# A change to a kernel

A Trainium2 kernel in Tile. Each change is traced through the code before it is run; then its result is given, and at the end why.

## The inputs

From the reference program:

~~~python
kernel_name = 'mk_decoder_preln_d1_seqx_r4_2af991'
~~~

The reference program's inputs, by name, type and shape:

~~~text
x: float32 [4, 512, 512]
ctx_2048: float32 [4, 64, 512]
L0_attn_Wq: float32 [2048, 512]
L0_attn_Wk: float32 [2048, 512]
L0_attn_Wv: float32 [2048, 512]
L0_attn_Wa: float32 [16, 512]
L0_attn_Wb: float32 [16, 512]
L0_attn_Wg: float32 [2048, 512]
L0_attn_Wo: float32 [512, 2048]
L0_attn_cw_q: float32 [2048, 4]
L0_attn_cb_q: float32 [2048]
L0_attn_cw_k: float32 [2048, 4]
L0_attn_cb_k: float32 [2048]
L0_attn_cw_v: float32 [2048, 4]
L0_attn_cb_v: float32 [2048]
L0_attn_A_log: float32 [16]
L0_attn_dt_bias: float32 [16]
L0_attn_norm_w: float32 [2048]
L0_xattn_Wq: float32 [512, 512]
L0_xattn_bq: float32 [512]
L0_xattn_Wkv: float32 [512, 1024]
L0_xattn_bkv: float32 [1024]
L0_xattn_Wp: float32 [512, 512]
L0_xattn_bp: float32 [512]
L0_ffn_ln1_w: float32 [512]
L0_ffn_ln2_w: float32 [512]
L0_ffn_wq: float32 [512, 2048]
L0_ffn_wk: float32 [512, 512]
L0_ffn_wv: float32 [512, 512]
L0_ffn_wo: float32 [2048, 512]
L0_ffn_qnorm_w: float32 [2048]
L0_ffn_knorm_w: float32 [512]
L0_ffn_router_w: float32 [512, 8]
L0_ffn_router_bias: float32 [8]
L0_ffn_wg: float32 [8, 512, 256]
L0_ffn_wu: float32 [8, 512, 256]
L0_ffn_wd: float32 [8, 256, 512]
~~~

## The kernel

This version passes the check below. Parts that the changes do not touch are left out, as marked.

~~~python
from contextlib import ExitStack
import numpy as np
import concourse.bass as bass
import concourse.tile as tile
from concourse import mybir
from concourse._compat import with_exitstack
F32 = mybir.dt.float32
AF = mybir.ActivationFunctionType
ALU = mybir.AluOpType
AX = mybir.AxisListType
PSUM = bass.MemoryType.PSUM
DRAM = bass.MemoryType.DRAM
P = 128
B, S, D = 4, 512, 512
NT = B * S // P
TB = S // P
KD = D // P
H1 = 16
HG = 2
NHG = H1 // HG
VD = H1 * P
M = 256
H2, HD2 = 16, 32
MAGIC = 1.5 * 2.0**23
H3, KV3, RD = 16, 4, 64
# ... lines 26 to 28 left out
C_ID, C_CAUSAL, C_ROPE, C_RANK, N_TAB = 0, 1, 2, 6, 7
def _tables():
    ta, t = np.zeros((P, N_TAB_A, P), np.float32), np.zeros((P, N_TAB, P), np.float32)
    r, c = np.arange(P)[:, None], np.arange(P)[None, :]
# ... lines 33 to 36 left out
    ta[:, C_INV : C_INV + 8] = np.eye(32, dtype=np.float32).reshape(1, 8, P)
    ta[:, C_ID4 : C_ID4 + 4] = (r == c)[:, None, :]
    t[:, C_CAUSAL] = np.where(c <= r, 0.0, MASKED)
    inv = (np.float32(1.0) / np.float32(1e6) ** (np.arange(0, RD, 2, dtype=np.float32) / np.float32(RD))).astype(np.float32)
    ang = (np.arange(S, dtype=np.float32)[:, None] * inv[None, :]).astype(np.float32)
    cos, sin = np.cos(ang), np.sin(ang)
    rope = np.concatenate([cos, cos, -sin, sin], axis=1).reshape(TB, P, P)
    t[:, C_ROPE : C_ROPE + TB] = rope.transpose(1, 0, 2)
    t[:, C_RANK, :NE] = np.arange(NE, 0, -1)
    return ta, t
def row(ap, shape):
    return ap.partition_broadcast(shape[0])
@with_exitstack
def decoder(ctx: ExitStack, tc: tile.TileContext, a: dict, out: bass.AP):
    nc = tc.nc
    x_t = a["x"].rearrange("(i p) d -> p i d", p=P)
    out_t = out.rearrange("(i p) d -> p i d", p=P)
    const = ctx.enter_context(tc.tile_pool(name="const", bufs=1))
    tab = const.tile([P, N_TAB, P], F32, name="tab")
    nc.sync.dma_start(tab, a["tables"])
    ident = tab[:, C_ID, :]
    mhalf = const.tile([P, 64], F32, name="mhalf")
    nc.vector.memset(mhalf, -0.5)
    def over(ap, n):
        return ap.unsqueeze(1).to_broadcast([P, n, ap.shape[1]])
    def along(ap, n):
        return ap.unsqueeze(2).to_broadcast([P, ap.shape[1], n])
    def rsqrt(dst, src, pool, add=0.0, mul=1.0):
        n = src.shape[1]
        t = pool.tile([P, 64], F32, name="rsq")
        nc.vector.tensor_scalar(t[:, :n], src, mul, add, ALU.mult, ALU.add)
        nc.gpsimd.tensor_tensor(dst, t[:, :n], mhalf[:, :n], ALU.pow)
    def layernorm(dst, src, pool):
        n = src.shape[1]
        mv = pool.tile([P, 4, 2], F32, name="ln_mv")
        for i in range(n):
            st = pool.tile([P, 6], F32, name="ln_st")
            nc.vector.bn_stats(st, src[:, i, :])
            nc.vector.bn_aggr(mv[:, i, :], st)
        rs = pool.tile([P, 4], F32, name="ln_rs")
# ... lines 77 to 82 stand in the diff
        keep = st.enter_context(tc.tile_pool(name="a_keep", bufs=1))
        wp = st.enter_context(tc.tile_pool(name="a_w", bufs=1))
        seq = st.enter_context(tc.tile_pool(name="a_seq", bufs=2))
        live = st.enter_context(tc.tile_pool(name="a_live", bufs=6))
        w2 = st.enter_context(tc.tile_pool(name="a_2", bufs=2))
        small = st.enter_context(tc.tile_pool(name="a_small", bufs=4))
        p_b = st.enter_context(tc.tile_pool(name="a_pb", bufs=4, space=PSUM))
        p_s = st.enter_context(tc.tile_pool(name="a_ps", bufs=2, space=PSUM))
        p_o = st.enter_context(tc.tile_pool(name="a_po", bufs=1, space=PSUM))
        tab_a = keep.tile([P, C_INV, P], F32, name="tab_a")
        nc.sync.dma_start(tab_a, a["a_tables"][:, 0:C_INV, :])
        up, ones1 = tab_a[:, C_UP, :], tab_a[:, C_ONE, 0:1]
        id4 = tab_a[:, C_ID4 : C_ID4 + 4, :].rearrange("p a b -> p (a b)")
        pp = keep.tile([P, 256], F32, name="pp")
        nc.sync.dma_start(pp, a["a_chan"])
        cw = pp[:, 0:192].rearrange("p (m h j) -> p m h j", m=3, h=H1)
        cb = pp[:, 192:240].rearrange("p (m h) -> p m h", m=3)
        nw = pp[:, 240:256]
        wab = keep.tile([P, KD, 32], F32, name="wab")
        nc.sync.dma_start(wab, a["a_wab"])
        dtb = keep.tile([P, H1], F32, name="dtb")
        nc.sync.dma_start(dtb, row(a["a_dt"], [P, H1]))
        alog = keep.tile([P, H1], F32, name="alog")
        nc.sync.dma_start(alog, row(a["a_alog"], [P, H1]))
        nc.scalar.activation(alog, alog, AF.Exp)
# ... lines 108 to 110 left out
        at_d = [dram.tile([HG * TB, CH], F32, name=f"at_d{n}") for n in range(SLOTS)]
        inv_d = [[dram.tile([HG * TB, CH], F32, name=f"{k}_d{n}") for k in "tx"] for n in range(2)]
        g_d = dram.tile([B, 2, H1 * TB, P], F32, name="g_d")
        r_d = [dram.tile([HG * TB, P], F32, name=f"r_d{n}") for n in range(SLOTS)]
        with tc.tile_pool(name="a_zero", bufs=1) as zp:
            zero = zp.tile([P, CH // P], F32, name="zero")
            nc.gpsimd.memset(zero, 0.0)
            for t in inv_d:
                for d in t:
                    nc.sync.dma_start(d.rearrange("c (p x) -> p c x", p=P), over(zero, HG * TB))
        elim = [keep.tile([2 * HG * TB * 4] + s, F32, name=n) for n, s in (("iA", [32, 32]), ("iT", [32, 32]), ("iW", [256]))]
        Yd = [keep.tile([P, TB, 64], F32, name=f"Y{n}") for n in range(2)]
# ... lines 123 to 131 left out
        def scale(dst, src, by, p):
            for c in range(TB):
                nc.scalar.activation(dst[:, c, :], src[:, c, :], AF.Identity, scale=by[:, p * TB + c : p * TB + c + 1])
        seqs = {}
        def prologue(b):
            x = []
            for c in range(TB):
                t = w2.tile([P, D], F32, name="x_in")
                nc.sync.dma_start(t, x_t[:, b * TB + c, :])
                x.append(t)
                if c % 2:
                    yield
                layernorm(t.unsqueeze(1), t.unsqueeze(1), small)
                if c == 0:
                    xnT = seq.tile([P, KD, S], F32, name="xnT")
                tp = p_b.tile([P, KD, P], F32, name="pb")
                for kd in range(KD):
                    nc.tensor.transpose(tp[:, kd, :], t[:, kd * P : (kd + 1) * P], ident)
                nc.scalar.copy(xnT[:, :, c * P : (c + 1) * P], tp)
                yield
            pab = p_b.tile([P, TB, 32], F32, name="pb")
            for c in range(TB):
                for kd in range(KD):
                    nc.tensor.matmul(pab[:, c, :], xnT[:, kd, c * P : (c + 1) * P], wab[:, kd, :], start=kd == 0, stop=kd == KD - 1)
            g_a, lg, beta, gam, ngam, gend, gall = (seq.tile([P, H1, TB], F32, name=n) for n in ("g_a", "lg", "beta", "gam", "ngam", "gend", "gall"))
            nc.scalar.activation(beta, pab[:, :, 16:32].rearrange("p i h -> p h i"), AF.Sigmoid)
            nc.vector.tensor_tensor(g_a, pab[:, :, 0:16].rearrange("p i h -> p h i"), along(dtb, TB), ALU.add)
# ... lines 159 to 178 left out
            pg = p_b.tile([P, 3, H1 * TB], F32, name="pb")
# ... lines 180 to 199 left out
            tp = p_b.tile([H1 * TB, 2, P], F32, name="pb")
# ... lines 201 to 217 left out
        def conv(b, hg, p, m, wt, dst):
            h = hg * HG + p
            xnT = seqs[b][0]
            pj = p_b.tile([P, S], F32, name="pb")
# ... lines 222 to 239 left out
        def stage1(m):
# ... lines 241 to 243 left out
            wk, wq = weights.pop((m, 1)), weights.pop((m, 0))
            def rows(n):
# ... lines 246 to 252 left out
            kT, kt = [], []
            ss = small.tile([P, HG * TB], F32, name="ss", bufs=2)
            for p in range(HG):
                t = live.tile([P, S], F32, name="kT")
# ... lines 257 to 261 left out
                tp = p_b.tile([P, TB, P], F32, name="pb")
# ... lines 263 to 286 left out
            for p in range(HG):
                scale(em[p], em[p], ee, p)
                pk = p_b.tile([P, TB, P], F32, name="pb")
# ... lines 290 to 292 left out
                at = w2.tile([P, TB, P], F32, name="at")
# ... lines 294 to 299 left out
            for p in range(HG):
# ... lines 301 to 309 left out
                pq = p_b.tile([P, TB, P], F32, name="pb")
# ... lines 311 to 318 left out
            pss = p_b.tile([P, HG * TB], F32, name="pb")
# ... lines 320 to 322 left out
            rq = small.tile([P, HG * TB], F32, name="rq", bufs=3)
# ... lines 324 to 369 left out
                x = w2.tile([P, TB, P], F32, name="X", bufs=4)
# ... lines 371 to 376 left out
        def stage2_values(m):
            b, hg = divmod(m, NHG)
            nr, rq = keys[m][4:]
            wv, wg = weights.pop((m, 2)), weights.pop((m, 3))
            tp = p_b.tile([HG * TB, P], F32, name="pb")
# ... lines 382 to 385 left out
            v_, gs = [], []
# ... lines 387 to 389 left out
                tp = p_b.tile([P, TB, P], F32, name="pb")
# ... lines 391 to 398 left out
                g = w2.tile([P, S], F32, name="gs", bufs=3)
# ... lines 400 to 408 left out
        def stage3(m):
            b, hg = divmod(m, NHG)
            xnT, beta, gam, ngam, gend, gall = seqs[b]
            kT, kd_, qg, pt, _, _ = keys.pop(m)
            Ts, Xs, ats = inverses.pop(m)
            v_, gs = pairs.pop(m)
            for p in range(HG):
                py = p_b.tile([P, TB, 64], F32, name="pb")
# ... lines 417 to 422 left out
                pt_ = p_b.tile([P, TB, 32], F32, name="pb")
                for c in range(TB):
                    nc.tensor.matmul(pt_[0:32, c, :], Xs[p][:, c, 32:64], Yd[p][:, c, 0:32], start=True, stop=True)
                px = p_b.tile([P, TB, 64], F32, name="pb")
# ... lines 427 to 434 left out
                py = p_b.tile([P, TB, 64], F32, name="pb")
# ... lines 436 to 442 left out
                px = p_b.tile([P, TB, 64], F32, name="pb")
# ... lines 444 to 454 left out
            po = [p_o.tile([P, TB, P], F32, name=f"po{p}") for p in range(HG)]
            for c in range(TB):
                cs = slice(c * P, (c + 1) * P)
                rs = []
                for p in range(HG):
# ... lines 460 to 463 left out
                    pk = p_s.tile([P, P], F32, name="ps")
                    nc.tensor.matmul(pk, kT[p][:, cs], st_[p], start=True, stop=True)
                    r = small.tile([P, P], F32, name="r", bufs=3)
                    nc.vector.scalar_tensor_tensor(r, pk, ngam[:, h, c : c + 1], v_[p][:, c, :], ALU.mult, ALU.add)
                    rs.append(r)
# ... lines 469 to 471 left out
                for p in range(HG):
                    pu = p_s.tile([P, P], F32, name="ps")
                    nc.tensor.matmul(pu, Xs[p][:, c, :], rs[p], start=True, stop=True)
                    u = small.tile([P, P], F32, name="u", bufs=4)
                    nc.scalar.copy(u, pu)
                    us.append(u)
                yield
                nst = list(st_)
                for p in range(HG):
                    h = hg * HG + p
                    if c < TB - 1:
                        pn = p_s.tile([P, P], F32, name="ps")
                        nc.tensor.matmul(pn, kd_[p][:, c, :], us[p], start=True, stop=True)
                        s_ = small.tile([P, P], F32, name="state", bufs=4)
                        if c == 0:
                            nc.scalar.copy(s_, pn)
# ... lines 488 to 490 left out
                for p in range(HG):
                    nc.tensor.matmul(po[p][:, c, :], us[p], pt[p][:, c, :], start=True, stop=c == 0)
                    if c > 0:
                        nc.tensor.matmul(po[p][:, c, :], st_[p], qg[p][:, cs], start=False, stop=True)
# ... lines 495 to 497 left out
            if hg == 0:
                acc[b] = w2.tile([P, S], F32, name="acc", bufs=1)
            for p in range(HG):
                o_ = w2.tile([P, S], F32, name="og", bufs=2)
                nc.vector.scalar_tensor_tensor(o_, chunks(po[p]), nw[:, hg * HG + p : hg * HG + p + 1], gs[p], ALU.mult, ALU.mult)
                og.append(o_)
            for p in range(HG):
                sq = w2.tile([P, S], F32, name="cv", bufs=5)
                nc.vector.tensor_tensor(sq, chunks(po[p]), rb[p], ALU.mult)
# ... lines 507 to 513 left out
        def output(m):
            b, hg = divmod(m, NHG)
            og = outs.pop(m)
            wot = wp.tile([P, HG, D], F32, name="wot", bufs=2)
            nc.sync.dma_start(wot, a["a_wo"][hg])
            for c in range(TB):
                pw = p_b.tile([P, D], F32, name="pb")
                for p in range(HG):
                    nc.tensor.matmul(pw, og[p][:, c * P : (c + 1) * P], wot[:, p, :], start=p == 0, stop=p == HG - 1)
                if hg == 0:
                    xa[c] = w2.tile([P, D], F32, name="xa", bufs=4)
                    nc.vector.tensor_copy(xa[c], pw)
                else:
                    nc.vector.tensor_tensor(xa[c], pw, xa[c], ALU.add)
                yield
            if hg == NHG - 1:
                pq = p_b.tile([P, TB], F32, name="pb")
                for c in range(TB):
                    nc.tensor.matmul(pq[:, c : c + 1], acc[b][:, c * P : (c + 1) * P], ones1, start=True, stop=True)
                rs = small.tile([P, TB], F32, name="a_rs")
                rsqrt(rs, pq, small, add=1e-6, mul=1.0 / VD)
                yield
                for c in range(TB):
                    xr = w2.tile([P, D], F32, name="x_in")
                    nc.sync.dma_start(xr, x_t[:, b * TB + c, :])
# ... lines 539 to 557 stand in the diff
        run(turns((stage2_inverse(0), 2), (stage1(1), 1)), stage2_values(0))
        for m in range(NP):
            rest = []
            if m:
                rest.append((output(m - 1), 1))
            if m + 2 < NP:
                if (m + 2) % NHG == 0:
                    assert (m + 2) // NHG in seqs
                rest.append((stage1(m + 2), 2))
            if m + 1 < NP:
                rest.append((stage2_values(m + 1), 1))
                rest.append((stage2_inverse(m + 1), 2))
            if (m + 4) % NHG == 0 and (m + 4) // NHG < B:
                rest.append((prologue((m + 4) // NHG), 1))
            rest = turns(*rest)
            for _ in stage3(m):
# ... lines 574 to 623 stand in the diff
            s = small.tile([P, H2], F32, name="fq_s")
            r = small.tile([P, H2], F32, name="fq_r")
            v = src.rearrange("p (n w) -> p n w", n=n)
            o = dst.rearrange("p (n w) -> p n w", n=n)
            nc.vector.tensor_reduce(s[:, :n], v, AX.X, ALU.max, apply_absolute_value=True)
            nc.vector.tensor_scalar(s[:, :n], s[:, :n], 1.0 / 127.0, 1e-8, ALU.mult, ALU.max)
            nc.vector.reciprocal(r[:, :n], s[:, :n])
            nc.vector.tensor_tensor(o, v, along(r[:, :n], width), ALU.mult)
            nc.vector.tensor_scalar(dst, dst, MAGIC, MAGIC, ALU.add, ALU.subtract)
            nc.vector.tensor_scalar(dst, dst, 127.0, -127.0, ALU.min, ALU.max)
            nc.gpsimd.tensor_tensor(o, o, along(s[:, :n], width), ALU.mult)
        ctxT = w1.tile([P, KD, M], F32, name="ctxT")
# ... lines 636 to 645 stand in the diff
            nc.vector.tensor_tensor(k, pk, bk, ALU.add)
# ... lines 647 to 655 stand in the diff
            nc.vector.tensor_scalar(v[:, :M], pv[:, :M], bv[:, c : c + 1], None, ALU.add)
            vq = w2.tile([P, D], F32, name="qq")
            quantised(vq[:, :M], v[:, :M], 1, M)
# ... lines 659 to 749 stand in the diff
            nc.scalar.activation(junk, src, AF.Square, accum_out=ss)
            r = small.tile([P, 1], F32, name="rms_r")
# ... lines 752 to 866 stand in the diff
        small = st.enter_context(tc.tile_pool(name="d_small", bufs=4))
        p_b = st.enter_context(tc.tile_pool(name="d_pb", bufs=2, space=PSUM))
        p_o = st.enter_context(tc.tile_pool(name="d_po", bufs=3, space=PSUM))
        ln2 = keep.tile([P, D], F32, name="ln2")
        nc.sync.dma_start(ln2, row(a["d_ln2"], [P, D]))
        rw = keep.tile([P, KD, NE], F32, name="rw")
        nc.sync.dma_start(rw, a["d_rw"].rearrange("(k p) e -> p k e", p=P))
        rb = keep.tile([P, NE], F32, name="rb")
        nc.sync.dma_start(rb, row(a["d_rb"], [P, NE]))
        def expert(e):
            wg = w2.tile([P, KD, NI], F32, name="wg")
            nc.sync.dma_start(wg, a["d_wg"][e].rearrange("(k p) c -> p k c", p=P))
            wu = w2.tile([P, KD, NI], F32, name="wu")
            nc.sync.dma_start(wu, a["d_wu"][e].rearrange("(k p) c -> p k c", p=P))
# ... lines 881 to 886 stand in the diff
        ss = keep.tile([P, NT], F32, name="ss")
        for i in range(NT):
            junk = w2.tile([P, D], F32, name="junk")
            nc.scalar.activation(junk, xs[:, i, :], AF.Square, accum_out=ss[:, i : i + 1])
        rr = keep.tile([P, NT], F32, name="rr")
        rsqrt(rr, ss, small, add=1e-6, mul=1.0 / D)
        for i in range(NT):
            h = w2.tile([P, D], F32, name="h")
            nc.vector.scalar_tensor_tensor(h, xs[:, i, :], rr[:, i : i + 1], ln2, ALU.mult, ALU.mult)
            tp = p_b.tile([P, KD, P], F32, name="pb")
            for kd in range(KD):
                nc.tensor.transpose(tp[:, kd, :], h[:, kd * P : (kd + 1) * P], ident)
            nc.scalar.copy(hT[:, :, i * P : (i + 1) * P], tp)
            for kd in range(KD):
                nc.tensor.matmul(plog[:, i, :], hT[:, kd, i * P : (i + 1) * P], rw[:, kd, :], start=kd == 0, stop=kd == KD - 1)
            x2 = w2.tile([P, D], F32, name="x2")
            nc.sync.dma_start(x2, x2d[i])
            nc.gpsimd.tensor_tensor(xs[:, i, :], xs[:, i, :], x2, ALU.add)
        sig = keep.tile([P, NT, NE], F32, name="sig")
        nc.scalar.activation(sig, plog, AF.Sigmoid)
        key = keep.tile([P, NT, NE], F32, name="key")
        nc.vector.tensor_tensor(key, sig, over(rb, NT), ALU.add)
        comb = keep.tile([P, NT, NE], F32, name="comb")
        hot = keep.tile([P, NT, NE], F32, name="hot")
        m = keep.tile([P, NT], F32, name="m")
        for n in range(2):
            nc.vector.tensor_reduce(m, key, AX.X, ALU.max)
            nc.vector.tensor_tensor(hot, key, along(m, NE), ALU.is_equal)
            nc.vector.tensor_tensor(hot, hot, over(tab[:, C_RANK, 0:NE], NT), ALU.mult)
            nc.vector.tensor_reduce(m, hot, AX.X, ALU.max)
            nc.vector.tensor_tensor(hot, hot, along(m, NE), ALU.is_equal)
# ... lines 918 to 923 left out
        nc.vector.tensor_reduce(m, comb, AX.X, ALU.add)
        nc.vector.reciprocal(m, m)
        nc.vector.tensor_tensor(comb, comb, along(m, NE), ALU.mult)
        for e in range(NE):
# ... lines 928 to 930 left out
            for b in range(B):
                act = w2.tile([P, NI // P, S], F32, name="act")
                for ic in range(NI // P):
                    pg, pu = (p_b.tile([P, S], F32, name=n) for n in ("pg", "pu"))
                    for w, pp_ in ((wg, pg), (wu, pu)):
                        for kd in range(KD):
                            nc.tensor.matmul(pp_, w[:, kd, ic * P : (ic + 1) * P], hT[:, kd, b * S : (b + 1) * S], start=kd == 0, stop=kd == KD - 1)
                    sg = w2.tile([P, S], F32, name="sg")
# ... lines 939 to 941 left out
                for c in range(TB):
                    i = b * TB + c
                    po = p_o.tile([P, D], F32, name="po", bufs=1)
                    for ic in range(NI // P):
                        nc.tensor.matmul(po, act[:, ic, c * P : (c + 1) * P], wd[:, ic, :], start=ic == 0, stop=ic == NI // P - 1)
                    nc.vector.scalar_tensor_tensor(xs[:, i, :], po, comb[:, i, e : e + 1], xs[:, i, :], ALU.mult, ALU.add)
                    if e == NE - 1:
                        nc.sync.dma_start(out_t[:, i, :], xs[:, i, :])
_OUT = (B, S, D)
def _layouts(i):
    def A(v):
        return np.ascontiguousarray(np.asarray(v))
    ta, t = _tables()
    d = {"tables": t, "a_tables": ta, "x": A(i["x"]).reshape(B * S, D)}
    w = np.stack([A(i[f"L0_attn_W{c}"]) for c in "qkvg"])
    d["a_w"] = A(w.reshape(4, NHG, HG * P, KD, P).transpose(1, 4, 0, 3, 2))
    d["a_wo"] = A(A(i["L0_attn_Wo"]).T.reshape(NHG, HG, P, D).transpose(0, 2, 1, 3))
    ab = np.concatenate([A(i["L0_attn_Wa"]), A(i["L0_attn_Wb"])])
    d["a_wab"] = A(ab.reshape(32, KD, P).transpose(2, 1, 0))
    cw = np.stack([A(i[f"L0_attn_cw_{c}"]) for c in "qkv"]).reshape(3, H1, P, 4)
# ... lines 962 to 970 left out
    d.update(b_wq=i["L0_xattn_Wq"], b_wkv=i["L0_xattn_Wkv"], b_wp=i["L0_xattn_Wp"], b_bq=i["L0_xattn_bq"], b_bp=i["L0_xattn_bp"])
    d.update(b_bk=bkv[:D], b_bv=bkv[D:].reshape(KD, P).T)
    f = {n: i[f"L0_ffn_{n}"] for n in ("wq", "wk", "wv", "wo", "qnorm_w", "knorm_w", "ln1_w", "ln2_w", "router_w", "router_bias", "wg", "wu", "wd")}
    d.update(c_wq=f["wq"], c_wk=f["wk"], c_wv=f["wv"], c_wo=f["wo"], c_qn=f["qnorm_w"], c_kn=f["knorm_w"], c_ln1=f["ln1_w"])
    d.update(d_ln2=f["ln2_w"], d_rw=f["router_w"], d_rb=f["router_bias"], d_wg=f["wg"], d_wu=f["wu"], d_wd=f["wd"])
# ... lines 976 to 993 left out
~~~

## The check

Each version is built for the chip and then run in the instruction-level simulator with its race detector on. The run must end, and the outputs must be finite and agree with the reference within bounds. A version can fail by a data race, a semaphore race, a deadlock, NaN or inf, wrong values, a read of memory that it has not written, or a refusal by the build. The simulator fills memory that was never written with NaN and refuses most reads of bytes that still belong to an earlier tile. Tile gives a tile its slot at its first write; tiles of one tag take their slots in the order in which the code first writes them, while other ready work may be reordered; a deadlock over slots is found when the kernel is built. The race detector takes semaphore waits and drains, with what follows from them, as order. Queue order serves between TensorE's matmuls and transposes, except in the row-tile case below; on another engine it does not order a compute instruction's write after an earlier compute instruction's read, whatever the distance. It also counts as data races, when nothing orders them, two engines on one PSUM bank and 32-partition quadrant, reads included; two matmuls from different row tiles of one tiling mode into one bank and quadrant; and two Pool instructions in which different Q7 cores both read or both write the same 16 partitions, the cores being counted from each operand's start partition. A wait on an engine's compute instruction covers its earlier compute instructions. Most reads of SBUF or PSUM bytes last written under another tensor's name are refused, padding included.

## Change 1, to the kernel above

~~~diff
--- before.py
+++ after.py
@@ -77,6 +77,19 @@
         rsqrt(rs[:, :n], mv[:, :n, 1], pool, add=1e-5)
         for i in range(n):
             nc.vector.tensor_scalar(dst[:, i, :], src[:, i, :], mv[:, i, 0:1], rs[:, i : i + 1], ALU.subtract, ALU.mult)
+    def run(*gs):
+        for g in gs:
+            for _ in g:
+                pass
+    def turns(*gs):
+        gs = [(g, n) for g, n in gs if g is not None]
+        while gs:
+            left = []
+            for g, n in gs:
+                if all(next(g, gs) is not gs for _ in range(n)):
+                    left.append((g, n))
+            gs = left
+            yield
     dram = ctx.enter_context(tc.tile_pool(name="dram", bufs=1, space=DRAM))
     x1d = dram.tile([NT, P, D], F32, name="x1d")
     with ExitStack() as st:
@@ -539,19 +552,6 @@
                     nc.vector.scalar_tensor_tensor(xr, xa[c], rs[:, c : c + 1], xr, ALU.mult, ALU.add)
                     nc.sync.dma_start(x1d[b * TB + c], xr)
                     yield
-        def run(*gs):
-            for g in gs:
-                for _ in g:
-                    pass
-        def turns(*gs):
-            gs = [(g, n) for g, n in gs if g is not None]
-            while gs:
-                left = []
-                for g, n in gs:
-                    if all(next(g, gs) is not gs for _ in range(n)):
-                        left.append((g, n))
-                gs = left
-                yield
         NP = B * NHG
         load_weights(0, 1, 0, 2, 3)
         run(prologue(0), stage1(0))
@@ -574,50 +574,39 @@
                 next(rest, None)
             run(rest)
         run(output(NP - 1))
-    stream = ctx.enter_context(tc.tile_pool(name="stream", bufs=1))
-    xs = stream.tile([P, NT, D], F32, name="xs")
-    for i in range(NT):
-        nc.sync.dma_start(xs[:, i, :], x1d[i])
-    cw_st = ctx.enter_context(ExitStack())
-    wc = cw_st.enter_context(tc.tile_pool(name="c_w", bufs=1))
-    c_wq = wc.tile([P, KD, H3 * P], F32, name="c_wq")
-    c_wk = wc.tile([P, KD, KV3 * P], F32, name="c_wk")
-    c_wv = wc.tile([P, KD, KV3 * P], F32, name="c_wv")
-    c_wo = wc.tile([P, H3, D], F32, name="c_wo")
     x2d = dram.tile([NT, P, D], F32, name="x2d")
+    x3d = dram.tile([NT, P, D], F32, name="x3d")
     with ExitStack() as st:
         keep = st.enter_context(tc.tile_pool(name="b_keep", bufs=1))
         small = st.enter_context(tc.tile_pool(name="b_small", bufs=4))
+        p_b = st.enter_context(tc.tile_pool(name="b_pb", bufs=3, space=PSUM))
+        p_s = st.enter_context(tc.tile_pool(name="b_ps", bufs=2, space=PSUM))
+        p_1 = st.enter_context(tc.tile_pool(name="b_p1", bufs=1, space=PSUM))
         prep = st.enter_context(ExitStack())
         w1 = prep.enter_context(tc.tile_pool(name="b_1", bufs=1))
         w2 = prep.enter_context(tc.tile_pool(name="b_prep", bufs=2))
-        p_s = st.enter_context(tc.tile_pool(name="b_ps", bufs=1, space=PSUM))
-        p_b = st.enter_context(tc.tile_pool(name="b_pb", bufs=2, space=PSUM))
-        p_o = st.enter_context(tc.tile_pool(name="b_po", bufs=1, space=PSUM))
-        p_a = st.enter_context(tc.tile_pool(name="b_pa", bufs=1, space=PSUM))
         wkv = w1.tile([P, KD, 2 * D], F32, name="wkv")
         ctx_s = w1.tile([P, 2, D], F32, name="ctx_s")
         nc.sync.dma_start(ctx_s, a["ctx"].rearrange("(k p) d -> p k d", p=P))
         nc.sync.dma_start(wkv, a["b_wkv"].rearrange("(k p) c -> p k c", p=P))
+        bk = w1.tile([P, D], F32, name="bk")
+        nc.sync.dma_start(bk, row(a["b_bk"], [P, D]))
+        bv = w1.tile([P, KD], F32, name="bv")
+        nc.sync.dma_start(bv, a["b_bv"])
         wq = keep.tile([P, KD, D], F32, name="wq")
         nc.sync.dma_start(wq, a["b_wq"].rearrange("(k p) c -> p k c", p=P))
         wpj = keep.tile([P, KD, D], F32, name="wpj")
         nc.sync.dma_start(wpj, a["b_wp"].rearrange("(k p) c -> p k c", p=P))
-        bq = keep.tile([P, D], F32, name="bq")
-        nc.sync.dma_start(bq, row(a["b_bq"], [P, D]))
-        bk = keep.tile([P, D], F32, name="bk")
-        nc.sync.dma_start(bk, row(a["b_bk"], [P, D]))
-        bp = keep.tile([P, D], F32, name="bp")
-        nc.sync.dma_start(bp, row(a["b_bp"], [P, D]))
-        bv = keep.tile([P, KD], F32, name="bv")
-        nc.sync.dma_start(bv, a["b_bv"])
-        for t, n in ((c_wq, "c_wq"), (c_wk, "c_wk"), (c_wv, "c_wv"), (c_wo, "c_wo")):
-            nc.sync.dma_start(t, a[n].rearrange("(k p) c -> p k c", p=P))
-        def transposed(src, pool, name):
+        rows = {}
+        for n, src, w in (("bq", "b_bq", D), ("bp", "b_bp", D), ("ln1", "c_ln1", D), ("qw", "c_qn", H3 * P), ("kw", "c_kn", KV3 * P)):
+            rows[n] = keep.tile([P, w], F32, name=n)
+            nc.sync.dma_start(rows[n], row(a[src], [P, w]))
+        bq, bp, ln1, qw, kw = rows.values()
+        def transposed(src, pool, name, bufs=2):
             tp = p_b.tile([P, KD, P], F32, name="pb")
             for kd in range(KD):
                 nc.tensor.transpose(tp[:, kd, :], src[:, kd * P : (kd + 1) * P], ident)
-            t = pool.tile([P, KD, P], F32, name=name)
+            t = pool.tile([P, KD, P], F32, name=name, bufs=bufs)
             nc.scalar.copy(t, tp)
             return t
         def quantised(dst, src, n, width):
@@ -636,10 +625,10 @@
         for kt in range(2):
             t = transposed(ctx_s[:, kt, :], w2, "xT")
             nc.vector.tensor_copy(ctxT[:, :, kt * P : (kt + 1) * P], t)
-        kT = keep.tile([P, KD, M], F32, name="kT")
-        val = keep.tile([P, 2, D], F32, name="val")
+        x_kT = keep.tile([P, KD, M], F32, name="x_kT")
+        x_val = keep.tile([P, 2, D], F32, name="x_val")
         for kt in range(2):
-            pk = p_o.tile([P, D], F32, name="po")
+            pk = p_b.tile([P, D], F32, name="pb")
             for kd in range(KD):
                 nc.tensor.matmul(pk, ctxT[:, kd, kt * P : (kt + 1) * P], wkv[:, kd, 0:D], start=kd == 0, stop=kd == KD - 1)
             k = w2.tile([P, D], F32, name="xn")
@@ -647,9 +636,9 @@
             kq = w2.tile([P, D], F32, name="qq")
             quantised(kq, k, H2, HD2)
             t = transposed(kq, w2, "xT")
-            nc.vector.tensor_copy(kT[:, :, kt * P : (kt + 1) * P], t)
+            nc.vector.tensor_copy(x_kT[:, :, kt * P : (kt + 1) * P], t)
         for c in range(KD):
-            pv = p_o.tile([P, D], F32, name="po")
+            pv = p_b.tile([P, D], F32, name="pb")
             for kd in range(KD):
                 nc.tensor.matmul(pv[:, :M], wkv[:, kd, D + c * P : D + (c + 1) * P], ctxT[:, kd, :], start=kd == 0, stop=kd == KD - 1)
             v = w2.tile([P, D], F32, name="xn")
@@ -659,91 +648,11 @@
             tp = p_b.tile([P, KD, P], F32, name="pb")
             for kt in range(2):
                 nc.tensor.transpose(tp[:, kt, :], vq[:, kt * P : (kt + 1) * P], ident)
-            nc.scalar.copy(val[:, :, c * P : (c + 1) * P], tp[:, 0:2, :])
+            nc.scalar.copy(x_val[:, :, c * P : (c + 1) * P], tp[:, 0:2, :])
         prep.close()
         w2 = st.enter_context(tc.tile_pool(name="b_2", bufs=2))
-        def queries(i):
-            xn = w2.tile([P, D], F32, name="xn")
-            layernorm(xn.unsqueeze(1), xs[:, i : i + 1, :], small)
-            xT = transposed(xn, w2, "xT")
-            pq = p_o.tile([P, D], F32, name="po")
-            for kd in range(KD):
-                nc.tensor.matmul(pq, xT[:, kd, :], wq[:, kd, :], start=kd == 0, stop=kd == KD - 1)
-            q = w2.tile([P, D], F32, name="q")
-            nc.vector.tensor_tensor(q, pq, bq, ALU.add)
-            nc.scalar.mul(q, q, float(1.0 / np.sqrt(np.float32(HD2))))
-            qq = w2.tile([P, D], F32, name="qq")
-            quantised(qq, q, H2, HD2)
-            return transposed(qq, w2, "qT")
-        def probabilities(qT, cc, ssum):
-            ps = p_s.tile([P, 4, 2, M], F32, name="ps")
-            for c in range(2):
-                for j in range(4):
-                    r = slice(j * HD2, (j + 1) * HD2)
-                    nc.tensor.matmul(ps[:, j, c, :], qT[r, 2 * cc + c, :], kT[r, 2 * cc + c, :], start=True, stop=True)
-            nm = small.tile([P, 8], F32, name="nm")
-            nc.vector.tensor_reduce(nm, ps.rearrange("p j c m -> p (j c) m"), AX.X, ALU.max, negate=True)
-            e = w2.tile([P, 8, M], F32, name="e")
-            for n in range(8):
-                h = (2 * cc + n % 2) * 4 + n // 2
-                nc.scalar.activation(e[:, n, :], ps[:, n // 2, n % 2, :], AF.Exp, bias=nm[:, n : n + 1], accum_out=ssum[:, h : h + 1])
-            ef = e.rearrange("p n m -> p (n m)")
-            nc.gpsimd.tensor_scalar(ef, ef, 255.0, MAGIC, ALU.mult, ALU.add)
-            return e
-        def weighted(e, cc, pa):
-            for m in range(4):
-                tp = p_b.tile([P, 4, P], F32, name="pb")
-                for n in range(2):
-                    for kt in range(2):
-                        nc.tensor.transpose(tp[:, 2 * n + kt, :], e[:, 2 * m + n, kt * P : (kt + 1) * P], ident)
-                eT = w2.tile([P, 4, P], F32, name="eT", bufs=3)
-                nc.vector.tensor_scalar(eT, tp, MAGIC, None, ALU.subtract)
-                for n in range(2):
-                    h = (2 * cc + n) * 4 + m
-                    for kt in range(2):
-                        nc.tensor.matmul(pa[:, h * HD2 : (h + 1) * HD2], eT[:, 2 * n + kt, :], val[:, kt, h * HD2 : (h + 1) * HD2], start=kt == 0, stop=kt == 1)
-        qT = queries(0)
-        ssum = small.tile([P, H2], F32, name="ssum")
-        e = probabilities(qT, 0, ssum)
-        for i in range(NT):
-            pa = p_a.tile([P, D], F32, name="pa")
-            e1 = probabilities(qT, 1, ssum)
-            if i + 1 < NT:
-                qT = queries(i + 1)
-            weighted(e, 0, pa)
-            if i + 1 < NT:
-                ssum_next = small.tile([P, H2], F32, name="ssum")
-                e = probabilities(qT, 0, ssum_next)
-            weighted(e1, 1, pa)
-            nc.vector.tensor_scalar(ssum, ssum, 255.0, None, ALU.mult)
-            nc.vector.reciprocal(ssum, ssum)
-            at = w2.tile([P, D], F32, name="q")
-            nc.vector.tensor_tensor(at.rearrange("p (h d) -> p h d", h=H2), pa.rearrange("p (h d) -> p h d", h=H2), along(ssum, HD2), ALU.mult)
-            aT = transposed(at, w2, "xT")
-            pw = p_o.tile([P, D], F32, name="po")
-            for kd in range(KD):
-                nc.tensor.matmul(pw, aT[:, kd, :], wpj[:, kd, :], start=kd == 0, stop=kd == KD - 1)
-            x2 = w2.tile([P, D], F32, name="x2")
-            nc.vector.tensor_tensor(x2, pw, bp, ALU.add)
-            nc.gpsimd.tensor_tensor(x2, x2, xs[:, i, :], ALU.add)
-            nc.sync.dma_start(x2d[i], x2)
-            layernorm(xs[:, i : i + 1, :], x2.unsqueeze(1), small)
-            if i + 1 < NT:
-                ssum = ssum_next
-    with ExitStack() as st:
-        keep = st.enter_context(tc.tile_pool(name="c_keep", bufs=1))
-        w2 = st.enter_context(tc.tile_pool(name="c_2", bufs=2))
-        small = st.enter_context(tc.tile_pool(name="c_small", bufs=4))
-        p_s = st.enter_context(tc.tile_pool(name="c_ps", bufs=2, space=PSUM))
-        p_b = st.enter_context(tc.tile_pool(name="c_pb", bufs=2, space=PSUM))
-        p_o = st.enter_context(tc.tile_pool(name="c_po", bufs=2, space=PSUM))
-        ln1 = keep.tile([P, D], F32, name="ln1")
-        nc.sync.dma_start(ln1, row(a["c_ln1"], [P, D]))
-        qw = keep.tile([P, H3 * P], F32, name="qw")
-        nc.sync.dma_start(qw, row(a["c_qn"], [P, H3 * P]))
-        kw = keep.tile([P, KV3 * P], F32, name="kw")
-        nc.sync.dma_start(kw, row(a["c_kn"], [P, KV3 * P]))
-        SC = float(1.0 / np.sqrt(P))
+        wc = st.enter_context(tc.tile_pool(name="c_w", bufs=3))
+        SC2 = 1.0 / P
         def rms(src, n):
             ss = small.tile([P, 1], F32, name="rms_s")
             junk = w2.tile([P, D], F32, name="junk", bufs=1)
@@ -752,115 +661,233 @@
             rsqrt(r, ss, small, add=1e-6, mul=1.0 / n)
             return r
         def rope(t, n, c):
-            v = t.rearrange("p (h d) -> p h d", h=n)
+            u = t.rearrange("p (h d) -> p h d", h=n)
             ang = tab[:, C_ROPE + c, :]
-            t1 = w2.tile([P, 8, RD], F32, name="rope_c", bufs=1)
-            t2 = w2.tile([P, 8, RD], F32, name="rope_s", bufs=1)
+            t1 = w2.tile([P, 4, RD], F32, name="rope_c")
+            t2 = w2.tile([P, 4, RD], F32, name="rope_s")
             hd = RD // 2
-            for h0 in range(0, n, 8):
-                m = min(8, n - h0)
-                u = v[:, h0 : h0 + m, :]
-                nc.gpsimd.tensor_tensor(t2[:, :m, 0:hd], u[:, :, hd:RD], over(ang[:, RD : RD + hd], m), ALU.mult)
-                nc.gpsimd.tensor_tensor(t2[:, :m, hd:RD], u[:, :, 0:hd], over(ang[:, RD + hd : 2 * RD], m), ALU.mult)
-                nc.vector.tensor_tensor(t1[:, :m, :], u[:, :, 0:RD], over(ang[:, 0:RD], m), ALU.mult)
-                nc.vector.tensor_tensor(u[:, :, 0:RD], t1[:, :m, :], t2[:, :m, :], ALU.add)
-        kv = {}
+            nc.gpsimd.tensor_tensor(t2[:, :n, 0:hd], u[:, :, hd:RD], over(ang[:, RD : RD + hd], n), ALU.mult)
+            nc.gpsimd.tensor_tensor(t2[:, :n, hd:RD], u[:, :, 0:hd], over(ang[:, RD + hd : 2 * RD], n), ALU.mult)
+            nc.vector.tensor_tensor(t1[:, :n, :], u[:, :, 0:RD], over(ang[:, 0:RD], n), ALU.mult)
+            nc.vector.tensor_tensor(u[:, :, 0:RD], t1[:, :n, :], t2[:, :n, :], ALU.add)
+        hTs = {}
+        def cross(i):
+            xi = w2.tile([P, D], F32, name="xi")
+            nc.sync.dma_start(xi, x1d[i])
+            yield
+            xn = w2.tile([P, D], F32, name="xn", bufs=1)
+            layernorm(xn.unsqueeze(1), xi.unsqueeze(1), small)
+            yield
+            xT = transposed(xn, w2, "xT")
+            yield
+            pq = p_b.tile([P, D], F32, name="pb")
+            for kd in range(KD):
+                nc.tensor.matmul(pq, xT[:, kd, :], wq[:, kd, :], start=kd == 0, stop=kd == KD - 1)
+            q = w2.tile([P, D], F32, name="xq", bufs=1)
+            nc.vector.tensor_tensor(q, pq, bq, ALU.add)
+            yield
+            nc.scalar.mul(q, q, float(1.0 / np.sqrt(np.float32(HD2))))
+            qq = w2.tile([P, D], F32, name="qq", bufs=1)
+            quantised(qq, q, H2, HD2)
+            yield
+            yield
+            qT = transposed(qq, w2, "x_qT")
+            yield
+            ssum = small.tile([P, H2], F32, name="ssum", bufs=2)
+            pa = p_1.tile([P, D], F32, name="pa")
+            def weighted(e, hs):
+                tp = p_b.tile([P, 4, P], F32, name="pb")
+                for n in range(2):
+                    for kt in range(2):
+                        nc.tensor.transpose(tp[:, 2 * n + kt, :], e[:, n, kt * P : (kt + 1) * P], ident)
+                eT = w2.tile([P, 4, P], F32, name="x_eT")
+                nc.vector.tensor_scalar(eT, tp, MAGIC, None, ALU.subtract)
+                yield
+                for n, h in enumerate(hs):
+                    for kt in range(2):
+                        nc.tensor.matmul(pa[:, h * HD2 : (h + 1) * HD2], eT[:, 2 * n + kt, :], x_val[:, kt, h * HD2 : (h + 1) * HD2], start=kt == 0, stop=kt == 1)
+            before = None
+            for n in range(0, H2, 2):
+                hs = (n, n + 1)
+                ps = p_1.tile([P, 2, M], F32, name="x_ps")
+                for m, h in enumerate(hs):
+                    r = slice(h % 4 * HD2, (h % 4 + 1) * HD2)
+                    nc.tensor.matmul(ps[:, m, :], qT[r, h // 4, :], x_kT[r, h // 4, :], start=True, stop=True)
+                nm = small.tile([P, 2], F32, name="nm")
+                nc.vector.tensor_reduce(nm, ps, AX.X, ALU.max, negate=True)
+                e = w2.tile([P, 2, M], F32, name="x_e", bufs=3)
+                for m, h in enumerate(hs):
+                    nc.scalar.activation(e[:, m, :], ps[:, m, :], AF.Exp, bias=nm[:, m : m + 1], accum_out=ssum[:, h : h + 1])
+                ef = e.rearrange("p n m -> p (n m)")
+                nc.gpsimd.tensor_scalar(ef, ef, 255.0, MAGIC, ALU.mult, ALU.add)
+                yield
+                if before:
+                    yield from weighted(*before)
+                before = (e, hs)
+            nc.vector.tensor_scalar(ssum, ssum, 255.0, None, ALU.mult)
+            nc.vector.reciprocal(ssum, ssum)
+            yield
+            yield from weighted(*before)
+            at = w2.tile([P, D], F32, name="xn", bufs=1)
+            nc.vector.tensor_tensor(at.rearrange("p (h d) -> p h d", h=H2), pa.rearrange("p (h d) -> p h d", h=H2), along(ssum, HD2), ALU.mult)
+            yield
+            aT = transposed(at, w2, "xT")
+            yield
+            pw = p_b.tile([P, D], F32, name="pb")
+            for kd in range(KD):
+                nc.tensor.matmul(pw, aT[:, kd, :], wpj[:, kd, :], start=kd == 0, stop=kd == KD - 1)
+            x2 = w2.tile([P, D], F32, name="x2")
+            nc.vector.tensor_tensor(x2, pw, bp, ALU.add)
+            nc.gpsimd.tensor_tensor(x2, x2, xi, ALU.add)
+            nc.sync.dma_start(x2d[i], x2)
+            yield
+            x3 = w2.tile([P, D], F32, name="x3")
+            layernorm(x3.unsqueeze(1), x2.unsqueeze(1), small)
+            nc.sync.dma_start(x3d[i], x3)
+            yield
+            r = rms(x3, D)
+            h = w2.tile([P, D], F32, name="xn", bufs=1)
+            nc.vector.scalar_tensor_tensor(h, x3, r, ln1, ALU.mult, ALU.mult)
+            yield
+            hTs[i] = transposed(h, w2, "hT", bufs=3)
+            yield
+        kv, qs = {}, {}
+        chunk_q = [(a["c_wk"], 0), (a["c_wv"], 0)] + [(a["c_wq"], g * D) for g in range(4)]
+        ahead_q, ahead_o = [], []
+        def load_q(n):
+            w, c0 = chunk_q[n % len(chunk_q)]
+            t = wc.tile([P, KD, D], F32, name="c_q")
+            nc.sync.dma_start(t, w[:, c0 : c0 + D].rearrange("(k p) c -> p k c", p=P))
+            ahead_q.append(t)
+        def load_o(n):
+            t = wc.tile([P, 4, D], F32, name="c_o", bufs=2)
+            nc.sync.dma_start(t, a["c_wo"][n % 4 * D : (n % 4 + 1) * D].rearrange("(k p) c -> p k c", p=P))
+            ahead_o.append(t)
         def qkv(i):
             c = i % TB
+            hT = hTs.pop(i)
+            def project(n):
+                w = ahead_q.pop(0)
+                pj = p_b.tile([P, D], F32, name="pb")
+                for kd in range(KD):
+                    nc.tensor.matmul(pj, hT[:, kd, :], w[:, kd, :], start=kd == 0, stop=kd == KD - 1)
+                if 6 * i + n + 3 < 6 * NT:
+                    load_q(6 * i + n + 3)
+                return pj
+            def channels(t, dst):
+                tp = p_b.tile([P, 4, P], F32, name="pb")
+                for n in range(4):
+                    nc.tensor.transpose(tp[:, n, :], t[:, n * P : (n + 1) * P], ident)
+                nc.scalar.copy(dst, tp)
             kT, val = (w2.tile([P, KV3, P], F32, name=n, bufs=TB + 1) for n in ("kT", "val"))
             kv[i] = (kT, val)
-            r = rms(xs[:, i, :], D)
-            h = w2.tile([P, D], F32, name="h", bufs=1)
-            nc.vector.scalar_tensor_tensor(h, xs[:, i, :], r, ln1, ALU.mult, ALU.mult)
-            tp = p_b.tile([P, KD, P], F32, name="pb")
-            for kd in range(KD):
-                nc.tensor.transpose(tp[:, kd, :], h[:, kd * P : (kd + 1) * P], ident)
-            hT = w2.tile([P, KD, P], F32, name="hT", bufs=1)
-            nc.scalar.copy(hT, tp)
-            def project(w, c0):
-                pj = p_o.tile([P, D], F32, name="po")
-                for kd in range(KD):
-                    nc.tensor.matmul(pj, hT[:, kd, :], w[:, kd, c0 : c0 + D], start=kd == 0, stop=kd == KD - 1)
-                return pj
-            pk = project(c_wk, 0)
+            pk = project(0)
             rk = rms(pk, KV3 * P)
             kk = w2.tile([P, KV3 * P], F32, name="kk", bufs=1)
             nc.vector.scalar_tensor_tensor(kk, pk, rk, kw, ALU.mult, ALU.mult)
+            yield
             rope(kk, KV3, c)
-            pv = project(c_wv, 0)
+            pv = project(1)
             nc.scalar.copy(val.rearrange("p g d -> p (g d)"), pv)
-            q = w2.tile([P, H3 * P], F32, name="q", bufs=1)
+            yield
+            channels(kk, kT)
             sq = small.tile([P, 4], F32, name="sq")
+            before = None
+            qT = []
             for g in range(4):
-                pq = project(c_wq, g * D)
+                pq = project(2 + g)
                 junk = w2.tile([P, D], F32, name="junk", bufs=1)
                 nc.scalar.activation(junk, pq, AF.Square, accum_out=sq[:, g : g + 1])
-                nc.vector.tensor_copy(q[:, g * D : (g + 1) * D], pq)
+                q = w2.tile([P, D], F32, name="q")
+                nc.vector.tensor_tensor(q, pq, qw[:, g * D : (g + 1) * D], ALU.mult)
+                rope(q, 4, c)
+                yield
+                if before is not None:
+                    qT.append(w2.tile([P, 4, P], F32, name="qT", bufs=7))
+                    channels(before, qT[-1])
+                    yield
+                before = q
             rq = small.tile([P, 1], F32, name="rq")
             nc.vector.tensor_reduce(rq, sq, AX.X, ALU.add)
-            rsqrt(rq, rq, small, add=1e-6, mul=1.0 / (H3 * P))
-            nc.vector.scalar_tensor_tensor(q, q, rq, qw, ALU.mult, ALU.mult)
-            rope(q, H3, c)
-            tp = p_b.tile([P, KV3, P], F32, name="pb")
-            for g in range(KV3):
-                nc.tensor.transpose(tp[:, g, :], kk[:, g * P : (g + 1) * P], ident)
-            nc.scalar.copy(kT, tp)
-            qT = w2.tile([P, H3, P], F32, name="qT")
-            for g in range(4):
-                tp = p_b.tile([P, 4, P], F32, name="pb")
-                for n in range(4):
-                    nc.tensor.transpose(tp[:, n, :], q[:, (4 * g + n) * P : (4 * g + n + 1) * P], ident)
-                nc.scalar.copy(qT[:, 4 * g : 4 * g + 4, :], tp)
-            return qT
-        qT = qkv(0)
-        for i in range(NT):
+            rsqrt(rq, rq, small, add=1e-6 / SC2, mul=1.0 / (H3 * P) / SC2)
+            yield
+            qT.append(w2.tile([P, 4, P], F32, name="qT", bufs=7))
+            channels(before, qT[-1])
+            qs[i] = (qT, rq)
+        def attention(i):
             c = i % TB
             tiles = [kv[k] for k in range(i - c, i + 1)]
             nk = (c + 1) * P
-            nextq = None
+            qT, rq = qs.pop(i)
             oT = w2.tile([P, H3, P], F32, name="oT", bufs=1)
-            def scores(hp):
-                ps = p_s.tile([P, 2, S], F32, name="ps")
-                for n in range(2):
-                    for k, (kT, _) in enumerate(tiles):
-                        nc.tensor.matmul(ps[:, n, k * P : (k + 1) * P], qT[:, 2 * hp + n, :], kT[:, hp // 2, :], start=True, stop=True)
-                diag = ps[:, :, nk - P : nk]
-                nc.vector.tensor_tensor(diag, diag, over(tab[:, C_CAUSAL, :], 2), ALU.add)
-                nm = small.tile([P, 2], F32, name="nm")
-                nc.vector.tensor_reduce(nm, ps[:, :, :nk], AX.X, ALU.max, negate=True)
-                nc.vector.tensor_scalar(nm, nm, SC, None, ALU.mult)
-                e = w2.tile([P, 2, S], F32, name="e")
-                es = small.tile([P, 2], F32, name="es")
-                for n in range(2):
-                    nc.scalar.activation(e[:, n, :nk], ps[:, n, :nk], AF.Exp, bias=nm[:, n : n + 1], scale=SC, accum_out=es[:, n : n + 1])
+            both = 2 if c < 2 else 1
+            def scores(g, out):
+                e = w2.tile([P, 4, S], F32, name="e")
+                es = small.tile([P, 4], F32, name="es")
+                nm = small.tile([P, 4], F32, name="nm")
+                for n in range(0, 4, both):
+                    ps = p_s.tile([P, both, S // both], F32, name="ps")
+                    for m in range(both):
+                        for k, (kT, _) in enumerate(tiles):
+                            nc.tensor.matmul(ps[:, m, k * P : (k + 1) * P], qT[g][:, n + m, :], kT[:, g, :], start=True, stop=True)
+                    diag = ps[:, :, nk - P : nk]
+                    nc.vector.tensor_tensor(diag, diag, over(tab[:, C_CAUSAL, :], both), ALU.add)
+                    nc.vector.tensor_reduce(nm[:, n : n + both], ps[:, :, :nk], AX.X, ALU.max, negate=True)
+                    nc.vector.tensor_scalar(nm[:, n : n + both], nm[:, n : n + both], rq, None, ALU.mult)
+                    for m in range(both):
+                        nc.scalar.activation(e[:, n + m, :nk], ps[:, m, :nk], AF.Exp, bias=nm[:, n + m : n + m + 1], scale=rq, accum_out=es[:, n + m : n + m + 1])
+                    yield
                 nc.vector.reciprocal(es, es)
-                for n in range(2):
+                for n in range(4):
                     nc.vector.tensor_scalar(e[:, n, :nk], e[:, n, :nk], es[:, n : n + 1], None, ALU.mult)
-                return e
-            e = scores(0)
-            for hp in range(H3 // 2):
-                e_next = scores(hp + 1) if hp + 1 < H3 // 2 else None
-                po = p_o.tile([P, 2, P], F32, name="po")
-                for k0 in range(0, c + 1, 2):
-                    m = min(2, c + 1 - k0)
-                    tp = p_b.tile([P, 2, 2, P], F32, name="pb")
-                    for k in range(m):
-                        for n in range(2):
-                            nc.tensor.transpose(tp[:, k, n, :], e[:, n, (k0 + k) * P : (k0 + k + 1) * P], ident)
-                    eT = w2.tile([P, 2, 2, P], F32, name="eT")
-                    nc.scalar.copy(eT[:, :m], tp[:, :m])
-                    for k in range(m):
-                        nc.tensor.matmul(po, tiles[k0 + k][1][:, hp // 2, :], eT[:, k], start=k0 + k == 0, stop=k0 + k == c)
-                nc.vector.tensor_copy(oT[:, 2 * hp : 2 * hp + 2, :], po)
-                e = e_next
-                if hp == 4 and i + 1 < NT:
-                    nextq = qkv(i + 1)
-            pw = p_o.tile([P, D], F32, name="po")
-            for h in range(H3):
-                nc.tensor.matmul(pw, oT[:, h, :], c_wo[:, h, :], start=h == 0, stop=h == H3 - 1)
-            nc.vector.tensor_tensor(xs[:, i, :], pw, xs[:, i, :], ALU.add)
-            qT = nextq
-    cw_st.close()
+                out.append(e)
+                yield
+            def values(g, e):
+                po = p_1.tile([P, 4, P], F32, name="po")
+                for k, (_, val) in enumerate(tiles):
+                    tp = p_b.tile([P, 4, P], F32, name="pb")
+                    for n in range(4):
+                        nc.tensor.transpose(tp[:, n, :], e[:, n, k * P : (k + 1) * P], ident)
+                    eT = w2.tile([P, 4, P], F32, name="eT")
+                    nc.scalar.copy(eT, tp)
+                    yield
+                    nc.tensor.matmul(po, val[:, g, :], eT, start=k == 0, stop=k == c)
+                nc.vector.tensor_copy(oT[:, 4 * g : 4 * g + 4, :], po)
+                yield
+            es = []
+            yield from scores(0, es)
+            for g in range(4):
+                if g < 3:
+                    yield from scores(g + 1, es)
+                yield from values(g, es.pop(0))
+            x3 = w2.tile([P, D], F32, name="x3_in")
+            nc.sync.dma_start(x3, x3d[i])
+            pw = p_1.tile([P, D], F32, name="po")
+            for n in range(4):
+                w = ahead_o.pop(0)
+                for m in range(4):
+                    nc.tensor.matmul(pw, oT[:, 4 * n + m, :], w[:, m, :], start=n + m == 0, stop=n + m == 6)
+                if 4 * i + n + 2 < 4 * NT:
+                    load_o(4 * i + n + 2)
+                yield
+            nc.vector.tensor_tensor(x3, pw, x3, ALU.add)
+            nc.sync.dma_start(x3d[i], x3)
+        for n in range(3):
+            load_q(n)
+        for n in range(2):
+            load_o(n)
+        run(cross(0))
+        run(turns((cross(1), 2), (qkv(0), 1)))
+        for i in range(NT):
+            rest = []
+            if i + 1 < NT:
+                rest.append((qkv(i + 1), 1))
+            if i + 2 < NT:
+                rest.append((cross(i + 2), 2))
+            rest = turns(*rest)
+            for _ in attention(i):
+                next(rest, None)
+            run(rest)
     with ExitStack() as st:
         keep = st.enter_context(tc.tile_pool(name="d_keep", bufs=1))
         w2 = st.enter_context(tc.tile_pool(name="d_2", bufs=2))
@@ -881,6 +908,9 @@
             wd = w2.tile([P, NI // P, D], F32, name="wd")
             nc.sync.dma_start(wd, a["d_wd"][e].rearrange("(k p) c -> p k c", p=P))
             return wg, wu, wd
+        xs = keep.tile([P, NT, D], F32, name="xs")
+        for i in range(NT):
+            nc.sync.dma_start(xs[:, i, :], x3d[i])
         weights = expert(0)
         hT = keep.tile([P, KD, NT * P], F32, name="hT")
         plog = p_o.tile([P, NT, NE], F32, name="plog", bufs=1)
~~~

### Trace

1. The hunks, in order.
- Hunks 1 and 2: `run` and `turns` move to the outer scope, text unchanged.
- Hunk 3: `xs` and the resident `c_w` tiles go; DRAM tile `x3d` is added; PSUM pools become `b_pb` (3), `b_ps` (2), `b_p1` (1); `bk`, `bv` move to `w1`; `ln1`, `qw`, `kw` join `keep`; `transposed` gains `bufs`.
- Hunks 4 to 6: `kT`, `val` become `x_kT`, `x_val`; `pk`, `pv` take tag `pb`.
- Hunk 7: old `queries`, `probabilities`, `weighted` and the stage c pools go; `c_w` (3) and `SC2` appear.
- Hunk 8: `rope` on 4 heads; generators `cross`, `qkv`, `attention`; streamed weights `c_q`, `c_o`; PSUM tags `pa`, `x_ps`, `po`, `ps`.
- Hunk 9: stage d loads `xs` from `x3d`.

2. PSUM space. `pb` is at most [128, 512] fp32, one bank, times 3. `ps` is [P, 2, 256] or [P, 1, 512], 2 KiB, times 2. `p_1` holds `pa`, `x_ps` ([P, 2, 256] fp32, 2048 bytes) and `po`, one bank each. The total is 3+2+3 = 8 banks, which fits.

3. SBUF, KiB per partition, after `prep.close()`.
- const: 3.75.
- keep: `wq` 8, `wpj` 8, `bq`, `bp`, `ln1`, `kw` 8, `qw` 8, `x_kT` 4, `x_val` 4, giving 40.
- `c_w`: 3×8 + 2×8 = 40.
- `b_2`: xi 4, xn 2, xT 4, xq 2, qq 2, x_qT 4, x_eT 4, x_e 6, x2 4, x3 4, hT 6, junk 2, rope 4, kT 10, val 10, kk 2, q 4, qT 14, oT 8, e 16, eT 4, x3_in 4, giving 120.
- small: four `rsq` slots make 1, the other tags hold at most 64 bytes a slot, about 2 together.

The sum is about 207. The earlier `prep` pools hold 16+4+2+4 in `w1` and 12 in `w2`, and are closed. The usable figure is about 208 KiB. In bytes: 3,840 + 40,960 + 40,960 + 122,880 = 208,640, leaving about 4,200 for `small`. With 32-byte padding: rsq 1,024, fq_s and fq_r 512, ssum 128, and ln_mv, ln_st, ln_rs, nm, rms_s, rms_r, sq, rq, es at 128 each, 1,152, for 2,816 in all. It fits by about 1.3 KiB. Whether the closed `prep` space is reused while `keep` takes tiles created later (`x_kT`) depends on the builder, so a refusal remains a side risk.

4. The score matmuls in `cross`. The lines are `ps = p_1.tile([P, 2, M], F32, name="x_ps")`, `r = slice(h % 4 * HD2, (h % 4 + 1) * HD2)` and `nc.tensor.matmul(ps[:, m, :], qT[r, h // 4, :], x_kT[r, h // 4, :], start=True, stop=True)`.
- n = 0: h = 0 reads partitions 0:32 and writes bytes 0 to 1023. h = 1 reads partitions 32:64 and writes bytes 1024 to 2047.
- n = 6: h = 6 reads 64:96, h = 7 reads 96:128.
- n = 14: h = 14 and 15, the same two ranges.

The Trainium skill, "TensorE: Matmul & The Clock Gate", says the row tile comes from where `lhsT` and `rhs` start in SBUF. So each pair runs on two different 32-row tiles. Both outputs have 128 partitions (the free size of `qT[r, ..]` is 128) and lie in the single bank of `x_ps`, on all four quadrants.

5. Is anything ordering the pair? The two matmuls are consecutive on TensorE, and no instruction of another engine stands between them. The reduce `tensor_reduce(nm, ps, ...)` follows both. They write disjoint columns, and only queue order links them. The check does not accept queue order across row tiles of one tiling mode in one bank and quadrant. The Trainium skill, "PSUM — Partial Sum Buffer", states that different row tiles cannot access one bank at once and that software must synchronise them.

The removed code used `ps = p_s.tile([P, 4, 2, M])` with `ps[:, j, c, :]`: row tile j owned bank j, since 2×256×4 = 2048 bytes per j, and both c values in a bank shared a row tile. That separation is gone. The race arises at `cross(0)`, n = 0, on every schedule.

6. `pa` accumulation. Each head opens with `start=kt == 0` and closes at kt = 1 before the next head starts, on its own 32 columns. A later start clears bits only, so finished columns keep their data. All 16 heads are written before `at` reads: seven `weighted` calls in the loop and one after it. These matmuls contract over 128 rows, so no row tiles are involved.

7. The output projection: `start=n + m == 0, stop=n + m == 6`. The sum is 0 only at (0,0) and 6 only at (3,3), as both are at most 3. One start and one stop cover 16 matmuls, and `c_o` chunk n holds rows n·512 onward, heads 4n to 4n+3. Correct.

8. Scaling. `rsqrt` with `add=1e-6 / SC2` and `mul=1/(H3*P)/SC2` gives (128·(ms+eps))^-0.5, the old `rq` times `SC`. It is a per-token scalar and tokens lie on the partitions of `ps`, so applying it as `scale=rq` and to `nm` is equivalent. `rope` is linear, and `qw` is still applied before it. For c = 1, nk = 256 fills `S // both` = 256 exactly. For c = 2, 3 the width is 512.

9. Slots.
- `c_q`: three preloaded; `project(n)` loads index 6i+n+3 after its own matmuls, which free the slot. The last load is 95.
- `c_o`: two slots, with load 4i+n+2 issued after the use of chunk n.
- `kT`, `val`: at c = 3 four are live plus that of `qkv(i+1)`, equal to `TB + 1`.
- `qT`: four from tile i plus four from i+1 against 7 slots. For c = 0, `scores(0)` ends at the third yield of `attention` and frees `qT[0]`. For c ≥ 2 it ends at the fifth yield, while the fourth new `qT` is written after ten yields of `qkv`. No cycle forms.
- `xn` (1 slot): `xn` is read by its transposes before `at` is written, and `at` before `h`.
- `po` (1 slot) is held across yields in `values`, while the interleaved generators use `pb`, `pa` and `x_ps`. `pb` tiles are consumed before the next yield.

10. `x3d`. `cross(i)` writes `x3d[i]`; `attention(i)` reads it, then rewrites it; stage d reads it last. `cross(i)` is fully traced before `attention(i)`, so Tile sees each write before its read on the same DRAM tile. `hTs.pop(i+1)` finds its entry because `cross(i+1)` ended in the previous trip. The GpSimd operands in `rope` and `x2` are all SBUF and start at partition 0.

11. Forecast. Space fits narrowly by step 3, the slots show no cycle, and the values follow the old arithmetic. The certain fault is the one in steps 4 and 5: heads n and n+1 write one PSUM bank from two row tiles with only queue order between them. The run should stop with a data race at the first score pair of `cross(0)`, with an SBUF refusal as the lesser possibility.

Verdict before the run: it fails with a data race (chance of passing: 6 in 100).

### Result

The version failed with a data race.

~~~text
PsumBankConflict: PSUM bank conflict (core 0): PE WRITE(x_ps_17722) and the earlier PE WRITE(x_ps_17722) both use PSUM bank 6, partitions 0-31, and nothing orders them: the earlier instruction is PE instruction #5185 and engine PE is only synchronized with PE instructions through #5184. PSUM collision: two Tensor Engine matmuls from different row tiles (stationary operands at SBUF partitions 0 and 32, tiling mode 32x128) write the same PSUM bank quadrant (partitions 0-127 and 0-127) without ordering. The PE array runs different row tiles of one tiling mode concurrently; on trn2 this is NRT error 1004 (PSUM_COLLISION) at 4 or more fp32 columns per matmul and silently wrong sums at 1-2 columns.
Prior Instruction I-17723 :  PE Matmult wait:S[Activation_49]>=2068 out=[dt.float32@x_ps_17722_set:[[512, 128], [1, 256]]] in=[dt.float32@x_kT_17522_set:[[1024, 32], [1, 256]], dt.float32@x_qT_17718_set:[[512, 32], [1, 128]]] start_tensor_calc=True stop_tensor_calc=True tile_size=(32, 128) tile_position=(0, 0) 
Current Instruction I-17724 :  PE Matmult out=[dt.float32@x_ps_17722_set+256:[[512, 128], [1, 256]]] in=[dt.float32@x_kT_17522_set+32768:[[1024, 32], [1, 256]], dt.float32@x_qT_17718_set+16384:[[512, 32], [1, 128]]] start_tensor_calc=True stop_tensor_calc=True tile_size=(32, 128) tile_position=(32, 0)  update:S[PE_49]+=2
~~~

## Trying a fix

Steps 4 and 5 found this fault: I-17723 and I-17724 are the pair h = 0 and 1, from SBUF partitions 0 and 32, both in bank 6. Each `x_ps` bank needs a single row tile, so pairing h with h + 4 keeps the one-bank tile.

~~~diff
--- before.py
+++ after.py
@@ -709,5 +709,6 @@
             before = None
             for n in range(0, H2, 2):
-                hs = (n, n + 1)
+                h0 = n // 8 * 8 + n % 8 // 2
+                hs = (h0, h0 + 4)
                 ps = p_1.tile([P, 2, M], F32, name="x_ps")
                 for m, h in enumerate(hs):
~~~

Pairs become (0, 4) to (3, 7) and (8, 12) to (11, 15), covering all 16 heads. Equal `h % 4` gives one row tile per pair; the next pair waits for the activations that read the sole `x_ps` slot. `ssum`, `x_val` and `pa` are indexed by `h`, so values hold. No tile size or count changes. A second fault hidden later in the run is the remaining risk, and a moderate one. Chance of passing: 87 in 100.

The patched version passed the check.

The run confirms that pairing by equal `h % 4` removes the collision and that nothing later failed; the patched version was not run on a chip. The patch cures the fault and adds no wait. It gives up any overlap of a pair's two matmuls on different row tiles. "Each `x_ps` bank needs a single row tile" is too strong: the bank changes row tile between pairs, after a wait. A bank for each head of a pair would take nine banks, and there are eight.

## Why change 1 failed

The Trainium skill, "PSUM — Partial Sum Buffer", decides it: different row tiles of one tiling mode may not write one bank quadrant unsynchronised; one row tile needs queue order only. Before the change, `ps[:, j, c, :]` gave row tile j its own bank. Between pairs, the single `x_ps` slot is reused only after the reduce and the `Exp` activations. A chip would be harmed: that page gives error 1004 at 4 or more fp32 columns.

The trace in hindsight. Steps 4 and 5 decided it, and they hold. Step 1 miscounted the hunks: the diff has eight, not nine. The removal of `queries`, `probabilities` and `weighted` stands in hunk 6, and the hunks it calls 8 and 9 are 7 and 8. Step 10 says that `cross(i+1)` ended in the previous trip; for i = 0 it ended before the loop, in `run(turns((cross(1), 2), (qkv(0), 1)))`, so its conclusion stands.

Step 3 rested on the usable figure of about 208 KiB, and left the reuse of the `prep` space open. The kernel built and ran, which settles that doubt and the slot cycles of step 9. The patched version differs from the failing one only in how `hs` is formed, so the arithmetic of steps 6 to 8 and the `x3d` order of step 10 hold in the simulator. The trace named no second fault, and none showed.

To carry over. When a change regroups matmuls whose operands cover fewer than 128 partitions, list the row tile, the bank and the quadrants of each matmul. Matmuls from different row tiles of one tiling mode that would write one bank and quadrant need different banks or quadrants, a wait or an explicit drain between them, or a regrouping in which only one row tile writes there until a wait or an explicit drain, as in the patch.
